# A change to a kernel

A Trainium2 kernel in raw Bass. Each change is traced through the code before it is run; then its result is given, and at the end why.

## The inputs

From the reference program:

~~~python
kernel_name = 'mk_decoder_preln_d2_seqx_r8_0bd736'
~~~

The reference program's inputs, by name, type and shape:

~~~text
x: float32 [16, 256, 128]
ctx_512: float32 [16, 64, 64]
L0_attn_in_proj_w: float32 [512, 128]
L0_attn_conv_w: float32 [256, 1, 4]
L0_attn_conv_b: float32 [256]
L0_attn_x_proj_w: float32 [40, 256]
L0_attn_dt_proj_w: float32 [256, 8]
L0_attn_dt_proj_b: float32 [256]
L0_attn_A_log: float32 [256, 16]
L0_attn_D: float32 [256]
L0_attn_out_proj_w: float32 [128, 256]
L0_attn_gate_w: float32 [8, 128]
L0_attn_w1: float32 [8, 512, 128]
L0_attn_w2: float32 [8, 128, 512]
L0_xattn_Wk: float32 [128, 128]
L0_xattn_bk: float32 [128]
L0_xattn_Wq: float32 [128, 128]
L0_xattn_bq: float32 [128]
L0_xattn_Wv: float32 [128, 128]
L0_xattn_bv: float32 [128]
L0_xattn_Wck: float32 [64, 128]
L0_xattn_bck: float32 [128]
L0_xattn_Wcq: float32 [128, 128]
L0_xattn_bcq: float32 [128]
L0_xattn_Wcv: float32 [64, 128]
L0_xattn_bcv: float32 [128]
L0_xattn_Wp: float32 [128, 128]
L0_xattn_bp: float32 [128]
L0_ffn_clip_x: float32 [1]
L0_ffn_clip_down: float32 [1]
L0_ffn_w_gate: float32 [352, 128]
L0_ffn_w_up: float32 [352, 128]
L0_ffn_w_down: float32 [128, 352]
L1_attn_w_in: float32 [128, 128]
L1_attn_w_out: float32 [128, 128]
L1_attn_w_gate: float32 [128, 128]
L1_attn_b_gate: float32 [128]
L1_attn_log_decay: float32 [64]
L1_attn_frequency: float32 [64]
L1_attn_coupling: float32 [4, 16, 16]
L1_attn_w_mlp1: float32 [512, 128]
L1_attn_b_mlp1: float32 [512]
L1_attn_w_mlp2: float32 [128, 512]
L1_attn_b_mlp2: float32 [128]
L1_attn_ln1_g: float32 [128]
L1_attn_ln1_b: float32 [128]
L1_attn_ln2_g: float32 [128]
L1_attn_ln2_b: float32 [128]
L1_xattn_ln1_g: float32 [128]
L1_xattn_ln1_b: float32 [128]
L1_xattn_ln2_g: float32 [128]
L1_xattn_ln2_b: float32 [128]
L1_xattn_a1_wq: float32 [16, 128, 32]
L1_xattn_a1_wk: float32 [16, 128, 32]
L1_xattn_a1_wv: float32 [16, 128, 32]
L1_xattn_a1_li1_w: float32 [512, 128]
L1_xattn_a1_li1_b: float32 [128]
L1_xattn_a1_lnx_g: float32 [128]
L1_xattn_a1_lnx_b: float32 [128]
L1_xattn_a1_lny_g: float32 [128]
L1_xattn_a1_lny_b: float32 [128]
L1_xattn_a1_ln3_g: float32 [128]
L1_xattn_a1_ln3_b: float32 [128]
L1_xattn_a1_li2_w: float32 [128, 512]
L1_xattn_a1_li2_b: float32 [512]
L1_xattn_a1_li3_w: float32 [512, 128]
L1_xattn_a1_li3_b: float32 [128]
L1_xattn_a2_wq: float32 [16, 128, 32]
L1_xattn_a2_wk: float32 [16, 64, 32]
L1_xattn_a2_wv: float32 [16, 64, 32]
L1_xattn_a2_li1_w: float32 [512, 128]
L1_xattn_a2_li1_b: float32 [128]
L1_xattn_a2_lnx_g: float32 [128]
L1_xattn_a2_lnx_b: float32 [128]
L1_xattn_a2_lny_g: float32 [64]
L1_xattn_a2_lny_b: float32 [64]
L1_xattn_a2_ln3_g: float32 [128]
L1_xattn_a2_ln3_b: float32 [128]
L1_xattn_a2_li2_w: float32 [128, 512]
L1_xattn_a2_li2_b: float32 [512]
L1_xattn_a2_li3_w: float32 [512, 128]
L1_xattn_a2_li3_b: float32 [128]
L1_ffn_Wr: float32 [8, 128]
L1_ffn_W1: float32 [8, 512, 128]
L1_ffn_W2: float32 [8, 128, 256]
~~~

## The kernel

This version passes the check below. Parts that the changes do not touch are left out, as marked.

~~~python
import itertools
import math
from contextlib import ExitStack
import concourse.bass as bass
from concourse import mybir
F32 = mybir.dt.float32
BF16 = mybir.dt.bfloat16
I32 = mybir.dt.int32
U32 = mybir.dt.uint32
ACT = mybir.ActivationFunctionType
ALU = mybir.AluOpType
AX_X = mybir.AxisListType.X
P = 128
NB, L = 16, 256
NT = NB * L // P
TB = L // P
C = 128
EPS = 1e-5
HOLES, BLANKS = 17, 16
def wait(eng, sem, value):
    if isinstance(value, int) and value <= 0:
        return
    eng.wait_ge(sem, value)
def turns(eng, n, first=1, last=0):
    for t in range(min(first, n)):
        yield t
# ... lines 27 to 31 left out
class Steps:
    def __init__(self, eng, sem):
        self.eng, self.sem = eng, sem
        self.base, self.n = 0, 0
        self.turn, self.per_turn, self.origin, self.peeled = None, None, None, 0
    def begin(self, turn):
        if isinstance(turn, int):
            if self.origin is None:
                self.base += self.n
            else:
                assert self.n == self.per_turn or self.n == 0, (self.n, self.per_turn)
                self.base = self.origin + turn * self.per_turn if not isinstance(self.turn, int) else self.base + self.n
            self.peeled = turn + 1
        else:
            if self.origin is None:
                self.per_turn = self.n
                self.base += self.n
                self.origin = self.base - self.peeled * self.per_turn
            assert self.n == self.per_turn, (self.n, self.per_turn)
            self.base = self.origin + turn * self.per_turn
        self.turn, self.n = turn, 0
    def done(self, ins):
        self.n += 1
        ins.then_inc(self.sem, 1)
    def sync(self):
        self.eng.wait_ge(self.sem, self.base + self.n)
    def do(self, ins):
        self.done(ins)
        self.sync()
    def hold(self, cell):
        self.sync()
        self.done(self.eng.tensor_tensor(cell[:, 1:2], cell[:, 0:1], cell[:, 0:1], ALU.add))
class Scope:
# ... lines 65 to 71 left out
    def sb(self, name, shape, dt=F32):
        return self.ctx.enter_context(self.nc.sbuf_tensor(self.prefix + name, shape, dt))
    def ps(self, name, shape, dt=F32):
        return self.ctx.enter_context(self.nc.psum_tensor(self.prefix + name, shape, dt))
    def sem(self, name):
        self.sems.append(self.nc.alloc_semaphore(name=self.prefix + name))
        return self.sems[-1]
def load_all(sp, sem, pairs):
    for dst, src in pairs:
        sp.dma_start(dst, src).then_inc(sem, 16)
    return 16 * len(pairs)
class Norm:
    def __init__(self, sc, tag, tiles):
# ... lines 85 to 90 left out
        self.var_ready = sc.sem(tag + "var_ready")
        self.rstd_ready = sc.sem(tag + "rstd_ready")
        self.power_ready = sc.sem(tag + "power_ready")
# ... lines 94 to 103 left out
    def stats(self, nc, ve, st, turn, src):
# ... lines 105 to 107 left out
        for t in range(self.tiles):
            st.done(nc.vector.bn_stats(self.stat[:, t, 0:6], src(t)))
        st.hold(self.cell)
        for t in range(self.tiles):
            st.done(nc.vector.bn_aggr(self.stat[:, t, 6:8], self.stat[:, t, 0:6]))
        st.sync()
        nc.vector.tensor_scalar(self.var[:], self.stat[:, :, 7:8], EPS, None, ALU.add).then_inc(self.var_ready, 1)
    def scaled(self, nc, ve, st, turn, src, dst):
        ve.wait_ge(self.rstd_ready, turn + 1)
        for t in range(self.tiles):
            st.done(nc.vector.tensor_scalar(dst(t), src(t), self.stat[:, t, 6:7], self.rstd[:, t, 0:1],
                                            ALU.subtract, ALU.mult))
def identity(nc, eng, ident, sem):
    eng.memset(ident, 0.0).then_inc(sem, 1)
    eng.wait_ge(sem, 1)
    eng.affine_select(out=ident, in_=ident, compare_op=ALU.not_equal, fill=1.0, base=0,
                      pattern=[[-1, ident.shape[-1]]], channel_multiplier=1).then_inc(sem, 1)
def layout1(i, np):
    w1 = i["L0_attn_w1"].reshape(8, 4, P, C)
    inp, xp = i["L0_attn_in_proj_w"], i["L0_attn_x_proj_w"]
    return {
# ... lines 129 to 135 left out
        "s1_xp_dt": xp[0:8].T.reshape(2, P, 8).transpose(1, 0, 2),
        "s1_dt": i["L0_attn_dt_proj_w"].T,
        "s1_dtb": i["L0_attn_dt_proj_b"].reshape(2, P).T,
        "s1_alog": i["L0_attn_A_log"].reshape(2, P, 16).transpose(1, 0, 2),
# ... lines 140 to 145 stand in the diff
    TAPS = 4
    with ExitStack() as ctx:
        sc = Scope(nc, ctx, "s1_")
        win = sc.sb("win", [P, 512])
# ... lines 150 to 198 left out
        names = ("weights", "zeroed", "selected", "setup", "step", "h_ready", "xn_ready", "ss_ready", "rr_ready", "turned",
# ... lines 200 to 203 left out
        S = {n: sc.sem(n) for n in names}
        block = ctx.enter_context(nc.Block())
        def rows(buf, t):
            return buf[:, TB * t:TB * t + TB, :] if isinstance(t, int) else buf[:, bass.ds(t * TB, TB), :]
        def row(buf, t, g):
# ... lines 209 to 214 left out
        LOADED = 16 * 13
        @block.sync
        def _(sp):
            pairs = [(conv[:, k, :], dram["s1_conv"][k:k + 1, :].to_broadcast([P, 256])) for k in range(TAPS)]
            pairs += [(win[:], dram["s1_win"]), (convb[:], dram["s1_convb"]), (xp_bc[:], dram["s1_xp_bc"]),
# ... lines 220 to 225 stand in the diff
            pool.memset(xnT[:, 0:TAPS - 1], 0.0).then_inc(S["zeroed"], 1)
            for c in range(2):
                pool.memset(decay[c][:, :, 0:1], 0.0).then_inc(S["zeroed"], 1)
            pool.wait_ge(S["zeroed"], 4)
            for q in range(3):
                pool.affine_select(out=sel[32 * q:32 * q + 32], in_=sel[32 * q:32 * q + 32],
                                   compare_op=ALU.not_equal, fill=1.0, base=0, pattern=[[-1, 32], [0, P]],
                                   channel_multiplier=1).then_inc(S["selected"], 1)
# ... lines 234 to 239 left out
            def front(t, s):
                norm.root(nc, pool, t)
                pool.wait_ge(S["ss_ready"], t + 1)
                st.done(nc.gpsimd.tensor_tensor(rr[:], ss[:], norm.power[:, :, 0], ALU.pow))
# ... lines 244 to 250 left out
            def split(t, s):
# ... lines 252 to 255 left out
                st.done(nc.gpsimd.tensor_tensor(bcr[:], bc[:], bc3[s][0:32, :], ALU.subtract))
                st.hold(spare)
                st.done(nc.gpsimd.tensor_copy(bc3[s][32:64, :], bcr[:]))
# ... lines 259 to 270 left out
            def root_out(t):
                pool.wait_ge(S["oss_ready"], t + 1)
                st.done(nc.gpsimd.tensor_tensor(orr[:], oss[:], norm.power[:, :, 0], ALU.pow))
# ... lines 274 to 290 left out
        def _(ac):
            ac.wait_ge(S["weights"], LOADED)
# ... lines 293 to 336 left out
        def _(pe):
            pe.wait_ge(S["weights"], LOADED)
# ... lines 339 to 421 left out
        def _(ve):
# ... lines 423 to 429 left out
            def front1(t):
                norm.rows(nc, ve, st, t, lambda g: row(xres, t, g), lambda g: h[:, g, :])
                st.sync()
                for g in range(TB):
                    ins = nc.vector.tensor_tensor_reduce(sq[:, g, :], h[:, g, :], h[:, g, :], 1.0, 0.0, ALU.mult,
                                                         ALU.add, ss[:, g:g + 1])
                    if g < TB - 1:
                        st.done(ins)
                ins.then_inc(S["ss_ready"], 1)
                ve.tensor_tensor(rows(xres, t), rows(xres, t), h[:], ALU.add)
# ... lines 440 to 458 left out
            def inputs(t, g):
# ... lines 460 to 464 left out
                for c in range(2):
                    ins = nc.vector.tensor_tensor(state[:, c, GN * g:GN * g + GN, :], bcP[g % 2][:],
                                                  du[:, c:c + 1, :].to_broadcast([P, GN, L]), ALU.mult)
                    if c == 0:
                        st.done(ins)
# ... lines 470 to 478 left out
            def outputs(t, g):
# ... lines 480 to 482 left out
                for c in range(2):
                    part = state[:, c, GN * g:GN * g + GN, :]
                    ins = nc.vector.tensor_tensor(part, part, bcP[g % 2][:], ALU.mult)
                    if c == 0:
                        st.done(ins)
                ins.then_inc(S["bc_used"], 1)
            def gate(t, s):
# ... lines 490 to 492 left out
                for c in range(2):
                    st.done(nc.vector.scalar_tensor_tensor(out=yT[:, c, :], in0=u[s][:, c, :], scalar=dskip[:, c:c + 1],
# ... lines 495 to 497 left out
            def out1(t, s):
# ... lines 499 to 502 left out
                for g in range(TB):
                    ins = nc.vector.tensor_tensor_reduce(osq[:, g, :], o[:, g, :], o[:, g, :], 1.0, 0.0, ALU.mult,
                                                         ALU.add, oss[:, g:g + 1])
                    if g < TB - 1:
                        st.done(ins)
                ins.then_inc(S["oss_ready"], 1)
            def out2(t):
                ve.wait_ge(S["orr_ready"], t + 1)
                for g in range(TB):
                    ins = nc.vector.tensor_scalar(row(x2, t, g), o[:, g, :], orr[:, g:g + 1], None, ALU.mult)
# ... lines 513 to 547 left out
def stage1(nc, xres, ident, dram):
    with ExitStack() as ctx:
        x2 = Scope(nc, ctx, "").sb("x2", [P, NT, C])
        mamba(nc, xres, x2, ident, dram)
        sparse(nc, xres, ident, dram, "m1_", False, dram["m1_store"], src=x2)
def mlp(nc, xres, ident, dram, tag, src, dst):
    G = 4
    N = NT // G
    W = G * P
    H = 4
    with ExitStack() as ctx:
        sc = Scope(nc, ctx, tag)
# ... lines 560 to 574 left out
        S = {n: sc.sem(n) for n in names}
        block = ctx.enter_context(nc.Block())
        def row(buf, t, g):
# ... lines 578 to 582 left out
        def _(sp):
            load_all(sp, S["loaded"], [(w1[:], dram[tag + "w1"]), (b1[:], dram[tag + "b1"]), (w2[:], dram[tag + "w2"]),
                                       (b2[:], dram[tag + "b2"]), (ln[:], dram[tag + "ln"])])
        @block.gpsimd
        def _(pool):
            pool.memset(ones[:], 1.0).then_inc(S["ones_ready"], 1)
            norm.setup(pool)
            for t in turns(pool, N):
                norm.root(nc, pool, t)
# ... lines 592 to 594 left out
        def _(ac):
            def turn_in(t):
                ac.wait_ge(S["turned"], t + 1)
                wait(ac, S["hidden"], t * H)
                nc.scalar.activation(xT[:], turnP[:], ACT.Identity, scale=ln[:, 0:1], bias=ln[:, 1:2]
                                     ).then_inc(S["xT_ready"], 1)
            ac.wait_ge(S["loaded"], 80)
            turn_in(0)
            for t in turns(ac, N, last=1):
                for c in range(H):
                    ac.wait_ge(S["hidden"], t * H + c + 1)
                    if c == 0:
                        wait(ac, S["out"], t)
                    nc.scalar.activation(act[:, c, :], hidP[c][:], ACT.Gelu, bias=b1[:, c:c + 1]).then_inc(S["acted"], 1)
                if not last(t):
                    turn_in(t + 1)
        @block.tensor
        def _(pe):
            pe.wait_ge(S["loaded"], 80)
            pe.wait_ge(S["ones_ready"], 1)
            def front(t):
                pe.wait_ge(S["xn_ready"], t + 1)
                wait(pe, S["xT_ready"], t)
                for g in range(G):
                    ins = nc.tensor.transpose(turnP[:, g * P:(g + 1) * P], xn[:, g, :], ident[:])
                ins.then_inc(S["turned"], 1)
            front(0)
            for t in turns(pe, N, last=1):
                pe.wait_ge(S["xT_ready"], t + 1)
                for c in range(H):
                    wait(pe, S["acted"], (t - 1) * H + c + 1)
                    nc.tensor.matmul(hidP[c][:], w1[:, c, :], xT[:], start=True, stop=True).then_inc(S["hidden"], 1)
                if not last(t):
                    front(t + 1)
                wait(pe, S["out_used"], t)
                pe.wait_ge(S["acted"], t * H + H)
                for g in range(G):
                    nc.tensor.matmul(outP[:, g, :], ones[:], b2[:], start=True, stop=False)
                    for c in range(H):
                        ins = nc.tensor.matmul(outP[:, g, :], act[:, c, g * P:g * P + P], w2[:, c, :], start=False, stop=(c == H - 1))
                ins.then_inc(S["out"], 1)
        @block.vector
        def _(ve):
            st = Steps(ve, S["step"])
            def front(t):
                st.done(nc.vector.tensor_tensor(rows(dst, t), rows(dst, t), rows(src, t), ALU.add))
                wait(ve, S["turned"], t)
                norm.rows(nc, ve, st, t, lambda g: row(src, t, g), lambda g: xn[:, g, :])
                st.sync()
                nc.vector.tensor_copy(seen[:], xn[:, 0, 0:1]).then_inc(S["xn_ready"], 1)
            front(0)
            for t in turns(ve, N, last=1):
                st.begin(t)
                if not last(t):
                    front(t + 1)
                ve.wait_ge(S["out"], t + 1)
                nc.vector.tensor_tensor(rows(dst, t), rows(dst, t), outP[:], ALU.add).then_inc(S["out_used"], 1)
class Prepare:
    def __init__(self, nc, sc, src, hat, dst, affine, twice, add_to):
# ... lines 654 to 657 left out
        self.hat_ready = sc.sem("hat_ready")
# ... lines 659 to 661 left out
    def row(self, buf, b, g):
# ... lines 663 to 669 left out
    def step(self, ve, st, b, k):
        nc, last = self.nc, k == self.norms
        if k > 0:
            read = self.src if k == 1 else self.dst
            write = self.hat if last else self.dst
            self.norm.scaled(nc, ve, st, b * self.norms + k - 1, lambda g: self.row(read, b, g), lambda g: self.row(write, b, g))
            if self.affine and k == self.norms - 1:
# ... lines 677 to 681 left out
                if self.add_to is not None:
                    st.done(nc.vector.tensor_tensor(self.rows(self.add_to, b), self.rows(self.add_to, b), mine, ALU.add))
        if not last:
            read = self.src if k == 0 else self.dst
            self.norm.stats(nc, ve, st, b * self.norms + k, lambda g: self.row(read, b, g))
# ... lines 687 to 689 left out
def attend_self(nc, ident, dram, tag, hat, base, dst, kind, D, ln, bias, src, affine=None, twice=False):
# ... lines 691 to 701 left out
    with ExitStack() as ctx:
        sc = Scope(nc, ctx, tag)
# ... lines 704 to 741 left out
        S = {n: sc.sem(n) for n in names}
        made = {n: sc.sem("made_" + n) for n in items}
        used = {n: sc.sem("used_" + n) for n in items}
        prep = Prepare(nc, sc, src, hat, base if affine else None, affine, twice, None)
        block = ctx.enter_context(nc.Block())
# ... lines 747 to 782 left out
        LOADED = 16 * len(loads)
        @block.sync
        def _(sp):
            load_all(sp, S["loaded"], loads)
        @block.gpsimd
        def _(pool):
            pool.memset(ones[:], 1.0).then_inc(S["ones_ready"], 1)
            if kind == "causal":
                pool.memset(mask16[:], 0.0).then_inc(S["masks"], 1)
                pool.wait_ge(S["masks"], 1)
                pool.affine_select(out=mask16[:], in_=mask16[:], compare_op=ALU.is_ge, fill=NEG, base=0,
                                   pattern=[[-1, P]], channel_multiplier=1).then_inc(S["masks"], 1)
            else:
# ... lines 796 to 798 left out
                pool.affine_select(out=two, in_=two, compare_op=ALU.is_gt, fill=0.0, base=0,
                                   pattern=[[0, 2], [-1, P]], channel_multiplier=1).then_inc(S["masks"], 1)
# ... lines 801 to 805 left out
            st.done(nc.gpsimd.memset(cell[:], 0.0))
# ... lines 807 to 836 left out
        def _(ac):
            ac.wait_ge(S["loaded"], LOADED)
# ... lines 839 to 917 left out
        def _(pe):
            pe.wait_ge(S["loaded"], LOADED)
# ... lines 920 to 1040 left out
        def _(ve):
# ... lines 1042 to 1085 left out
            if affine:
                ve.wait_ge(S["loaded"], LOADED)
# ... lines 1088 to 1106 left out
def attend_cross(nc, ident, dram, tag, hat, base, dst, D, ln, bias, ctx_ln, affine=None, add_to=None):
# ... lines 1108 to 1114 left out
    NSEL = 4 if WIDE else 16
    HROWS = P // NSEL
    with ExitStack() as ctx:
        sc = Scope(nc, ctx, tag)
# ... lines 1119 to 1163 left out
        S = {n: sc.sem(n) for n in names}
        made = {n: sc.sem("made_" + n) for n in items}
        used = {n: sc.sem("used_" + n) for n in items}
        prep = Prepare(nc, sc, base, hat, base, affine, False, add_to) if affine else None
        block = ctx.enter_context(nc.Block())
# ... lines 1169 to 1198 left out
        LOADED = 16 * len(loads)
        @block.sync
        def _(sp):
            load_all(sp, S["loaded"], loads)
        @block.gpsimd
        def _(pool):
# ... lines 1205 to 1209 left out
            pool.affine_select(out=sel[:], in_=sel[:], compare_op=ALU.is_ge, fill=0.0, base=0,
                               pattern=[[-HROWS, NSEL]], channel_multiplier=1).then_inc(S["sel_ready"], 1)
            pool.wait_ge(S["sel_ready"], 2)
            pool.affine_select(out=sel[:], in_=sel[:], compare_op=ALU.is_ge, fill=0.0, base=HROWS - 1,
                               pattern=[[HROWS, NSEL]], channel_multiplier=-1).then_inc(S["sel_ready"], 1)
# ... lines 1215 to 1224 left out
            def stage_in(t, s):
                wait(pool, used["T"], t - 1)
                wait(pool, made["V"], t - 1)
# ... lines 1228 to 1281 left out
        def _(ac):
            ac.wait_ge(S["loaded"], LOADED)
# ... lines 1284 to 1362 left out
        def _(pe):
            pe.wait_ge(S["loaded"], LOADED)
# ... lines 1365 to 1427 left out
            def pv(t, s, u):
                i = u % 2
                pe.wait_ge(S["probT_ready"], t * U + u + 1)
                if u == 0:
                    pe.wait_ge(used["V"], t + 1)
# ... lines 1433 to 1460 left out
        def _(ve):
            st = Steps(ve, S["step"])
            st.begin(0)
            if ctx_ln:
                ve.wait_ge(S["loaded"], LOADED)
# ... lines 1466 to 1548 left out
def stage2(nc, xres, ident, dram):
    with ExitStack() as ctx:
        hat = Scope(nc, ctx, "").sb("hat2", [P, NT, C])
        attend_self(nc, ident, dram, "s2s_", hat, xres, xres, "causal", 8, False, True, xres)
        attend_cross(nc, ident, dram, "s2c_", hat, xres, xres, 8, False, True, False)
# ... lines 1554 to 1556 left out
def stage3(nc, xres, ident, dram):
    I = 352
    MC = [P, P, I - 2 * P]
    NC = len(MC)
    G = 4
    N = NT // G
# ... lines 1563 to 1565 left out
    with ExitStack() as ctx:
        sc = Scope(nc, ctx, "s3_")
# ... lines 1568 to 1602 left out
        names = ("loaded", "filled", "flat", "step", "w_q", "w_turned", "wT", "sig_ready", "xmax_ready", "xall_ready",
                 "xq_ready", "turned", "xqT_ready", "diag_ready", "wdrow_turned", "wdrow_ready", "gate", "up", "silu_ready",
                 "hid_ready", "hmax_ready", "hall_ready", "hq_ready", "out", "out_used", "id16", "y_ready")
        S = {n: sc.sem(n) for n in names}
        block = ctx.enter_context(nc.Block())
# ... lines 1608 to 1613 left out
        def row(buf, t, g):
# ... lines 1615 to 1621 left out
        def _(sp):
            sp.wait_ge(S["filled"], 2)
            cut = lambda w: w[0:2 * P, :].rearrange("(c p) h -> p c h", p=P)
            load_all(sp, S["loaded"],
                     [(wgu[:, 0, 0:2, :], cut(dram["s3_wg"])), (wgu[:, 1, 0:2, :], cut(dram["s3_wu"])),
                      (wgu[0:MC[2], 0, 2, :], dram["s3_wg"][2 * P:I, :]),
                      (wgu[0:MC[2], 1, 2, :], dram["s3_wu"][2 * P:I, :]),
                      (wd[:], dram["s3_wd"]), (clip[:], dram["s3_clip"].to_broadcast([P, 2]))])
        @block.gpsimd
        def _(pool):
            pool.memset(wgu[:, :, 2, :], 1.0).then_inc(S["filled"], 1)
            pool.memset(ones[:], 1.0).then_inc(S["filled"], 1)
            norm.setup(pool)
            for t in turns(pool, N):
                norm.root(nc, pool, t)
            pool.wait_ge(S["xmax_ready"], 1)
            nc.gpsimd.partition_all_reduce(xall[:], xmax[:], P, bass.bass_isa.ReduceOp.max).then_inc(S["xall_ready"], 1)
            pool.wait_ge(S["hmax_ready"], 1)
            nc.gpsimd.partition_all_reduce(hall[:], hmax[:], P, bass.bass_isa.ReduceOp.max).then_inc(S["hall_ready"], 1)
        @block.scalar
        def _(ac):
            nc.scalar.activation(ident16[:], ident[:], ACT.Copy).then_inc(S["id16"], 1)
            ac.wait_ge(S["loaded"], 16 * LOADS)
            nc.scalar.activation(sig[:], clip[:], ACT.Sigmoid).then_inc(S["sig_ready"], 1)
            ac.wait_ge(S["w_turned"], 1)
            nc.scalar.activation(wguT[:].rearrange("p a c f -> p (a c f)"), turnP[0][:, 0:2 * NC * P], ACT.Copy
                                 ).then_inc(S["wT"], 1)
            ac.wait_ge(S["w_turned"], 2)
            for c in range(NC):
                ins = nc.scalar.activation(wdT[0:MC[c], c, :], turnP[1][0:MC[c], c * P:(c + 1) * P], ACT.Copy)
            ins.then_inc(S["wT"], 1)
            ac.wait_ge(S["wdrow_turned"], 1)
            nc.scalar.activation(wdrow[:], upP[:, 0, 0:C], ACT.Copy).then_inc(S["wdrow_ready"], 1)
            for t, s in pairs(ac):
                ac.wait_ge(S["turned"], t + 1)
                nc.scalar.activation(cols(xqT[:], t), turnP[s][:, 0:W], ACT.Copy).then_inc(S["xqT_ready"], 1)
            for t in turns(ac, N):
                for c, m in enumerate(MC):
                    ac.wait_ge(S["gate"], t * NC + c + 1)
                    wait(ac, S["hid_ready"], (t - 1) * NC + c + 1)
                    nc.scalar.activation(silu[0:m, c, :], gateP[0:m, c, :], ACT.Silu, scale=guscale[0:m, c:c + 1]
                                         ).then_inc(S["silu_ready"], 1)
        @block.tensor
        def _(pe):
# ... lines 1666 to 1702 left out
        def _(ve):
# ... lines 1704 to 1707 left out
            ve.wait_ge(S["filled"], 2)
            st.done(nc.vector.tensor_reduce(wmax[:, 0:2 * NC], wgu[:].rearrange("p a c h -> p (a c) h"), AX_X, ALU.max,
# ... lines 1710 to 1713 left out
            for a in range(2):
                for c in range(NC):
                    st.done(nc.vector.tensor_scalar(wgu[:, a, c, :], wgu[:, a, c, :], winv[:, a * NC + c:a * NC + c + 1], QMAX,
                                                    ALU.mult, ALU.min))
            st.done(nc.vector.tensor_scalar(wd[:], wd[:], winv[:, 2 * NC:], QMAX, ALU.mult, ALU.min))
            st.sync()
            for b in (wgu, wd):
                st.done(nc.vector.tensor_scalar(b[:], b[:], -QMAX - 1.0, ROUND, ALU.max, ALU.add))
            st.sync()
            st.done(nc.vector.tensor_scalar(wguq[:], wgu[:], -ROUND, None, ALU.add))
# ... lines 1724 to 1726 left out
            for t in turns(ve, N):
                st.begin(t)
                norm.rows(nc, ve, st, t, lambda g: row(xres, t, g), lambda g: row(xn, t, g))
# ... lines 1730 to 1753 left out
            for c, m in enumerate(MC):
                st.done(nc.vector.tensor_reduce(hmaxs[0:m, c:c + 1], hid[0:m, c, :], AX_X, ALU.max, apply_absolute_value=True))
            st.done(nc.vector.memset(hmaxs[MC[2]:P, 2:3], 0.0))
# ... lines 1757 to 1763 left out
            for t, s in pairs(ve):
                rest.begin(t)
                for c, m in enumerate(MC):
                    rest.done(nc.vector.tensor_scalar(cols(hid[0:m, c, :], t), cols(hid[0:m, c, :], t), inv[0:m, 1:2], QMAX,
                                                      ALU.mult, ALU.min))
                rest.sync()
                for c, m in enumerate(MC):
                    rest.done(nc.vector.tensor_scalar(cols(hid[0:m, c, :], t), cols(hid[0:m, c, :], t), -QMAX - 1.0, ROUND,
# ... lines 1772 to 1781 left out
                rest.do(nc.vector.tensor_tensor(rows(xres, t), rows(xres, t), y[:].rearrange("p (g c) -> p g c", g=G), ALU.add))
# ... lines 1783 to 1789 left out
def stage4(nc, xres, ident, dram):
    K = 64
    G = 4
    N = NT // G
    W = G * P
    CH = W // K
# ... lines 1796 to 1803 left out
    with ExitStack() as ctx:
        sc = Scope(nc, ctx, "s4_")
# ... lines 1806 to 1854 left out
        S = {n: sc.sem(n) for n in names}
        scratch = nc.dram_tensor("s4_scratch", (3, K, 2 * K), F32, kind="Internal").ap()
        block = ctx.enter_context(nc.Block())
# ... lines 1858 to 1863 left out
        def row(buf, t, g):
# ... lines 1865 to 1868 left out
        def _(sp):
            load_all(sp, S["loaded"], [(win[:].rearrange("p a k -> p (a k)"), dram["s4_win"]), (wout[:], dram["s4_wout"]),
                                       (wg[:], dram["s4_wg"]), (bg[:], dram["s4_bg"]), (ld[:], dram["s4_ld"]),
                                       (fr[:], dram["s4_fr"]), (w1[:], dram["s4_w1"]), (b1[:], dram["s4_b1"]),
                                       (w2[:], dram["s4_w2"]), (b2[:], dram["s4_b2"]), (ln[:], dram["s4_ln"])])
            sp.wait_ge(S["zeroed"], 2)
            for i in range(4):
                sp.dma_start(cpl[16 * i:16 * i + 16, 16 * i:16 * i + 16], dram["s4_cpl"][i]).then_inc(S["blocks"], 16)
            sp.wait_ge(S["table_ready"], 1)
            sp.dma_start(scratch.rearrange("q k i -> k q i"), table[:]).then_inc(S["table_out"], 16)
            sp.wait_ge(S["table_out"], 16)
            for part_in in range(2):
                for part_out in range(2):
                    q = (0, 1)[part_out] if part_in == 0 else (2, 0)[part_out]
                    src = bass.AP(tensor=scratch.tensor, offset=q * K * 2 * K, ap=[[1, K], [2 * K, K], [1, K]])
                    sp.dma_start(mats[part_in * K:part_in * K + K, :, part_out, :], src).then_inc(S["mats_ready"], 16)
        @block.gpsimd
        def _(pool):
            pool.memset(cpl[:], 0.0).then_inc(S["zeroed"], 1)
            pool.memset(table[:], 0.0).then_inc(S["zeroed"], 1)
            pool.memset(ones[:], 1.0).then_inc(S["ones_ready"], 1)
            pool.iota(power[:], pattern=[[1, K]], base=0, channel_multiplier=0,
                      allow_small_or_imprecise_dtypes=True).then_inc(S["powers"], 1)
            pool.memset(hand[:], 0.0).then_inc(S["hand_ready"], 1)
            for a in range(2):
                pool.wait_ge(S["hand_ready"], a + 1)
                at = a * K + K - 1
                pool.affine_select(out=hand[:], in_=hand[:], compare_op=ALU.not_equal, fill=1.0, base=-257 * at,
                                   pattern=[[1, P]], channel_multiplier=256).then_inc(S["hand_ready"], 1)
            norm_a.setup(pool)
            norm_b.setup(pool)
            pool.wait_ge(S["powers"], 1)
            pool.wait_ge(S["mag_ready"], 1)
            nc.gpsimd.tensor_tensor(magp[:], magn[:].to_broadcast([K, K]), power[:], ALU.pow).then_inc(S["magp_ready"], 1)
            for t in turns(pool, N):
                norm_a.root(nc, pool, t)
                norm_b.root(nc, pool, t)
            def stage_in(t):
                wait(pool, S["cturned"], t)
                part = carr[:, t * CH:t * CH + CH, :] if isinstance(t, int) else carr[:, bass.ds(t * CH, CH), :]
                st.hold(cell)
                nc.gpsimd.tensor_copy(cs[:], part).then_inc(S["staged"], 1)
            st = Steps(pool, S["pool_step"])
            st.begin(0)
            st.done(nc.gpsimd.memset(cell[:], 0.0))
            pool.wait_ge(S["states_out"], 8)
            stage_in(0)
            norm_b.root(nc, pool, N)
            for t in turns(pool, N, last=1):
                st.begin(t)
                if not (isinstance(t, int) and t == N - 1):
                    stage_in(t + 1)
                    norm_b.root(nc, pool, t + 1 + N)
        @block.scalar
        def _(ac):
# ... lines 1924 to 1944 left out
            def back(t):
# ... lines 1946 to 1955 left out
            back(0)
            turn_in(0)
            for t in turns(ac, N, last=1):
# ... lines 1959 to 1963 left out
                if not (isinstance(t, int) and t == N - 1):
                    back(t + 1)
                    turn_in(t + 1)
        @block.tensor
        def _(pe):
# ... lines 1969 to 2047 left out
        def _(ve):
# ... lines 2049 to 2058 left out
            for part in (PI2, PI3):
                st.do(nc.vector.scalar_tensor_tensor(out=ang[:], in0=turn[:], scalar=-part, in1=ang[:], op0=ALU.mult, op1=ALU.add))
# ... lines 2061 to 2065 left out
            for q in range(2):
                st.done(nc.vector.tensor_tensor(table[:, q, K - 1:2 * K - 1], trig[:, q, :], magp[:], ALU.mult))
            st.sync()
            st.done(nc.vector.memset(table[:, 0, K - 1:K], 1.0))
            st.done(nc.vector.memset(table[:, 1, K - 1:K], 0.0))
            st.sync()
            nc.vector.tensor_scalar(table[:, 2, :], table[:, 1, :], -1.0, None, ALU.mult).then_inc(S["table_ready"], 1)
            for t, s in pairs(ve):
                st.begin(t)
                norm_a.rows(nc, ve, st, t, lambda g: row(xres, t, g), lambda g: row(x0, t, g))
                st.sync()
                wait(ve, S["turned"], t - 1)
                norm_b.rows(nc, ve, st, t, lambda g: row(x0, t, g), lambda g: xn[s][:, g, :])
# ... lines 2079 to 2082 left out
            def front(t, s):
# ... lines 2084 to 2087 left out
                rest.done(nc.vector.tensor_tensor(rows(xres, t), rows(xres, t), x1[:], ALU.add))
# ... lines 2089 to 2095 left out
            for t in turns(ve, N, last=1):
# ... lines 2097 to 2100 left out
                nc.vector.tensor_tensor(rows(xres, t), rows(xres, t), outP[:], ALU.add).then_inc(S["out_used"], 1)
# ... lines 2102 to 2125 left out
def sparse(nc, xres, ident, dram, tag, glu, store, src=None):
    G = 4
    N = NT // G
    E = 8
    HK = 2 if glu else 4
    D = C + 2
    BIG = 3.0e38
    CAP = NB * L
# ... lines 2134 to 2141 stand in the diff
        w1 = [sc.sb(f"w1{s}", [P, 4, P]) for s in range(B)]
        w2 = [sc.sb(f"w2{s}", [P, HK, C]) for s in range(B)]
        wr = sc.sb("wr", [P, E])
        norm = Norm(sc, "n_", G) if src is None else None
        row = sc.sb("row", [P, 2, NT, D])
        xnT = [sc.sb(f"xnT{s}", [P, G * P]) for s in range(2)]
        col = sc.sb("col", [P, NT, E])
        before = sc.sb("before", [P, P])
        ones = sc.sb("ones", [P, P])
        later = sc.sb("later", [P, E, NT])
        start = sc.sb("start", [P, E, NT])
        turn_w = sc.sb("turn_w", [P, E, CAP // W])
# ... lines 2154 to 2165 left out
        base = sc.sb("base", [P, E, NT])
# ... lines 2167 to 2169 left out
        full = sc.sb("full", [P, E, CAP // W])
# ... lines 2171 to 2176 left out
        map_row = sc.sb("map_row", [P, J], I32)
        map_own = sc.sb("map_own", [P, J], I32)
        xin = [sc.sb(f"xin{s}", [P, R, D]) for s in range(B)]
        xT = [sc.sb(f"xT{s}", [P, W]) for s in range(2)]
        silu = [sc.sb(f"silu{s}", [P, 2, W]) for s in range(2)]
# ... lines 2182 to 2188 stand in the diff
        yP = [sc.ps(f"yP{s}", [P, G * P]) for s in range(2)]
        names = ("weights", "consts", "step", "tail_step", "normed", "turned", "xnT_ready", "logits", "doubled", "apart", "exped",
                 "shares", "chosen", "ranked", "idx_ready", "map_ready", "sent", "xT_turned", "xT_ready", "hidden",
                 "gated", "acted", "summed", "scaled", "added")
# ... lines 2193 to 2199 stand in the diff
            return buf[:, i, :] if isinstance(i, int) else buf[:, bass.ds(i, 1), :]
        def group(buf, t):
            return buf[:, t * G:t * G + G, :] if isinstance(t, int) else buf[:, bass.ds(t * G, G), :]
        def tiles(eng):
            for q in turns(eng, J // B, first=2, last=1):
                for s in range(B):
                    yield q * B + s, s, q, (isinstance(q, int) and q == 0 and s == 0), (
                        isinstance(q, int) and q == J // B - 1 and s == B - 1)
# ... lines 2208 to 2210 left out
        def _(sp):
            load_all(sp, S["weights"], [(wr[:], dram[tag + "wr"])])
            sp.wait_ge(S["map_ready"], 1)
            sp.wait_ge(S["sent"], 16 * 2 * NT)
            for j, s, q, first, last in tiles(sp):
                wait(sp, S["scaled"], j - B + 1)
                r = sp.value_load(entry(map_row, j), min_val=0, max_val=E * CAP + E * W - W)
                e = sp.value_load(entry(map_own, j), min_val=0, max_val=E - 1)
                sp.dma_start(xin[s][:], xs[bass.ds(r, W), :].rearrange("(r p) c -> p r c", p=P)).then_inc(came[s], 16)
                sp.dma_start(w1[s][:], dram[tag + "w1"][:, bass.ds(e, 1), :, :].rearrange("p e k h -> p (e k) h")
                             ).then_inc(came[s], 16)
                sp.dma_start(w2[s][:], dram[tag + "w2"][:, bass.ds(e, 1), :, :].rearrange("p e k c -> p (e k) c")
                             ).then_inc(came[s], 16)
            for s in range(B):
# ... lines 2225 to 2233 stand in the diff
                      allow_small_or_imprecise_dtypes=True).then_inc(S["consts"], 1)
            pool.iota(start[:], pattern=[[CAP, E], [0, NT]], base=0, channel_multiplier=0,
                      allow_small_or_imprecise_dtypes=True).then_inc(S["consts"], 1)
            pool.iota(turn_w[:], pattern=[[0, E], [W, CAP // W]], base=0, channel_multiplier=0,
                      allow_small_or_imprecise_dtypes=True).then_inc(S["consts"], 1)
            pool.iota(tile_no[:], pattern=[[1, J], [0, E]], base=0, channel_multiplier=0,
                      allow_small_or_imprecise_dtypes=True).then_inc(S["consts"], 1)
            pool.iota(row[:, :, :, C], pattern=[[CAP, 2], [P, NT]], base=0, channel_multiplier=1,
                      allow_small_or_imprecise_dtypes=True).then_inc(S["consts"], 1)
            pool.memset(ones[:], 1.0).then_inc(S["consts"], 1)
            pool.memset(later[:], 1.0).then_inc(S["consts"], 1)
            pool.memset(before[:], 0.0).then_inc(S["consts"], 1)
            pool.wait_ge(S["consts"], 8)
            pool.memset(later[:, :, 0:1], 0.0).then_inc(S["consts"], 1)
            pool.affine_select(out=before[:], in_=before[:], compare_op=ALU.is_ge, fill=1.0, base=0,
                               pattern=[[-1, P]], channel_multiplier=1).then_inc(S["consts"], 1)
            if norm:
                norm.setup(pool)
                for t in turns(pool, N):
                    norm.root(nc, pool, t)
# ... lines 2254 to 2256 left out
            pool.wait_ge(filled, 32 * BLANKS)
            for t in range(NT):
                for k in range(2):
                    nc.gpsimd.indirect_dma_start(xs, bass.IndirectOffsetOnAxis(idx[:, k, t:t + 1], 0), row[:, k, t, :],
                                                 None).then_inc(S["sent"], 16)
            for j in range(J):
                s = j % B
                pool.wait_ge(S["scaled"], j + 1)
                for i in range(R):
                    nc.gpsimd.indirect_dma_start(acc, bass.IndirectOffsetOnAxis(to[s][:, i:i + 1], 0), y[s][:, i, :], None
                                                 ).then_inc(put[s], 16)
        @block.vector
        def _(ve):
            st = Steps(ve, S["step"])
            def front(t):
                if src is None:
                    norm.rows(nc, ve, st, t, lambda g: rows(xres, t, g), lambda g: rows(row[:, 0], t, g)[..., 0:C])
                else:
                    for g in range(G):
                        st.done(nc.vector.tensor_copy(rows(row[:, 0], t, g)[..., 0:C], rows(src, t, g)))
                st.sync()
                nc.vector.tensor_copy(count[:, 0:1], ends[:, 0:1]).then_inc(S["normed"], 1)
            def route():
                ve.wait_ge(S["logits"], N)
                ve.wait_ge(S["consts"], 10)
                wide = [P, NT, E]
                st.do(nc.vector.tensor_copy(lg[:], gateP[:, 0]))
                left = lg
                for k in range(2):
                    st.do(nc.vector.tensor_reduce(top[k][:], left[:], AX_X, ALU.max))
                    st.do(nc.vector.tensor_tensor(seek[:], left[:], top[k][:].to_broadcast(wide), ALU.is_lt))
# ... lines 2288 to 2302 left out
                st.do(nc.vector.tensor_tensor(base[:], cum[:], tot[:], ALU.subtract))
                st.do(nc.vector.tensor_tensor(base[:], base[:], start[:], ALU.add))
                st.do(nc.vector.tensor_tensor(slot[:], gateP[:, 0], base[:].rearrange("p e t -> p t e"), ALU.add))
                for k in range(2):
# ... lines 2307 to 2309 left out
                    if k == 0:
                        st.done(ins)
# ... lines 2312 to 2315 left out
                nc.vector.tensor_copy(row[:, 0, :, C + 1], share[:, :, 0]).then_inc(S["shares"], 1)
                nc.vector.tensor_tensor(row[:, 1, :, C + 1], share[:, :, 0], ex[:, :, 0], ALU.mult
                                        ).then_inc(S["shares"], 1)
                st.do(nc.vector.tensor_tensor(full[:], cum[:, :, NT - 1:NT].to_broadcast([P, E, CAP // W]), turn_w[:], ALU.is_gt))
# ... lines 2320 to 2328 left out
                st.do(nc.vector.scalar_tensor_tensor(out=place[:], in0=owner[:], scalar=float(CAP), in1=place[:],
# ... lines 2330 to 2337 left out
            def gate(j, s):
                ve.wait_ge(S["gated"], j + 1)
                wait(ve, S["summed"], j - 1)
                halves = hidP[s % 2][:].rearrange("p (h c) n -> p h c n", c=2)
                nc.vector.tensor_tensor(act[s % 2][:], halves[:, :, 0, :], silu[s % 2][:], ALU.mult
                                        ).then_inc(S["acted"], 1)
            def scale(j, s, q):
                ve.wait_ge(S["summed"], j + 1)
                wait(ve, put[s], q * 16 * R)
                st.done(nc.vector.tensor_copy(to[s][:], xin[s][:, :, C]))
                for i in range(R):
                    ins = nc.vector.tensor_scalar(y[s][:, i, :], yP[s % 2][:, i * C:i * C + C],
                                                  xin[s][:, i, C + 1:C + 2], None, ALU.mult)
                    if i < R - 1:
                        st.do(ins)
                ins.then_inc(S["scaled"], 1)
            st.do(nc.vector.memset(ends[:], 0.0))
# ... lines 2355 to 2359 left out
            for j, s, q, first, last in tiles(ve):
# ... lines 2361 to 2364 left out
                if not last:
                    turn_in(j + 1, (s + 1) % B, q)
                if glu:
                    gate(j, s)
                if not first:
# ... lines 2370 to 2378 stand in the diff
        @block.scalar
        def _(ac):
            for j in turns(ac, N // 2):
                for s in range(2):
                    t = j * 2 + s
                    ac.wait_ge(S["turned"], t + 1)
                    wait(ac, S["logits"], t - 1)
                    nc.scalar.activation(xnT[s][:], turnP[s][:], ACT.Copy).then_inc(S["xnT_ready"], 1)
                    nc.scalar.activation(group(row[:, 1], t)[..., 0:C], group(row[:, 0], t)[..., 0:C], ACT.Copy
                                         ).then_inc(S["doubled"], 1)
            ac.wait_ge(S["apart"], 1)
            nc.scalar.activation(ex[:], ex[:], ACT.Exp).then_inc(S["exped"], 1)
            for j, s, q, first, last in tiles(ac):
                ac.wait_ge(S["hidden"], j + 1)
                if glu:
                    wait(ac, S["acted"], j - 1)
                    halves = hidP[s % 2][:].rearrange("p (h c) n -> p h c n", c=2)
                    nc.scalar.activation(silu[s % 2][:], halves[:, :, 1, :], ACT.Silu).then_inc(S["gated"], 1)
                else:
                    wait(ac, S["summed"], j - 1)
                    nc.scalar.activation(act[s % 2][:], hidP[s % 2][:], ACT.Gelu).then_inc(S["acted"], 1)
        @block.tensor
        def _(pe):
            pe.wait_ge(S["weights"], 16)
            for t in range(N):
# ... lines 2404 to 2406 left out
                for g in range(G):
                    ins = nc.tensor.transpose(turnP[s][:, g * P:(g + 1) * P], row[:, 0, t * G + g, 0:C], ident[:])
                ins.then_inc(S["turned"], 1)
                pe.wait_ge(S["xnT_ready"], t + 1)
                for g in range(G):
                    ins = nc.tensor.matmul(gateP[:, 0, t * G + g, :], xnT[s][:, g * P:(g + 1) * P], wr[:], start=True,
                                           stop=True)
                ins.then_inc(S["logits"], 1)
            pe.wait_ge(S["chosen"], 1)
            pe.wait_ge(S["consts"], 10)
            nc.tensor.matmul(gateP[:, 0], before[:], both[:], start=True, stop=True)
            nc.tensor.matmul(gateP[:, 1], ones[:], both[:], start=True, stop=True).then_inc(S["ranked"], 1)
            def turn(j, s, q):
                pe.wait_ge(came[s], 48 * q + 48)
                wait(pe, S["xT_ready"], j - 1)
                for i in range(R):
                    ins = nc.tensor.transpose(turnP[s % 2][:, i * P:i * P + P], xin[s][:, i, 0:C], ident[:])
# ... lines 2424 to 2430 left out
            def out(j, s):
                pe.wait_ge(S["acted"], j + 1)
                wait(pe, S["scaled"], j - 1)
                for i in range(R):
# ... lines 2435 to 2440 left out
            for j, s, q, first, last in tiles(pe):
                if not last:
                    turn(j + 1, (s + 1) % B, q if s < B - 1 else q + 1)
                hid(j, s)
                if not first:
                    out(j - 1, (s - 1) % B)
            out(J - 1, (J - 1) % B)
def stage5(nc, xres, ident, dram):
    with ExitStack() as ctx:
        sc = Scope(nc, ctx, "s5_")
# ... lines 2451 to 2453 left out
        attend_self(nc, ident, dram, "s5a_", hat, x, xo, "after", 32, True, False, xres,
                    affine=(dram["s5ln1_g"], dram["s5ln1_b"]), twice=True)
        mlp(nc, xres, ident, dram, "s5m_", xo, x)
        attend_cross(nc, ident, dram, "s5c_", hat, x, xo, 32, True, False, True,
                     affine=(dram["s5ln2_g"], dram["s5ln2_b"]), add_to=xres)
        mlp(nc, xres, ident, dram, "s5n_", xo, xres)
# ... lines 2460 to 2464 left out
def stage6(nc, xres, ident, dram):
    sparse(nc, xres, ident, dram, "m6_", True, dram["m6_store"])
# ... lines 2467 to 2477 left out
def build(nc, dram, out):
    with ExitStack() as ctx:
        sc = Scope(nc, ctx, "")
        xres = sc.sb("xres", [P, NT, C])
        ident = sc.sb("ident", [P, P])
        came = sc.sem("came")
        ready = sc.sem("ready")
        gone = sc.sem("gone")
        blank = sc.sb("blank", [P, HOLES, C + 2])
        blanked = sc.sem("blanked")
        filled = sc.sem("filled")
# ... lines 2489 to 2501 stand in the diff
                sp.wait_ge(came, 16)
            @block.gpsimd
            def _(pool):
                pool.memset(blank[:], 0.0).then_inc(blanked, 1)
                pool.wait_ge(blanked, 1)
                pool.iota(blank[:, :, C], pattern=[[1, HOLES]], base=2 * NB * L, channel_multiplier=HOLES,
                          allow_small_or_imprecise_dtypes=True).then_inc(blanked, 1)
                identity(nc, pool, ident[:], ready)
        for stage in STAGES:
            stage(nc, xres, ident, dram)
        with nc.Block() as block:
            @block.sync
            def _(sp):
                sp.dma_start(out.rearrange("(t p) c -> p t c", p=P), xres[:]).then_inc(gone, 16)
                sp.wait_ge(gone, 16)
def kernel(**inputs):
# ... lines 2518 to 2522 left out
    arrays, dram = {}, {}
    for name, a in laid.items():
        a = np.ascontiguousarray(a)
        arrays["in_" + name] = a
        dram[name] = nc.dram_tensor("in_" + name, a.shape, mybir.dt.from_np(a.dtype), kind="ExternalInput").ap()
    out = nc.dram_tensor("out", (NB * L, C), F32, kind="ExternalOutput").ap()
# ... lines 2529 to 2531 left out
~~~

## The check

Each version is built for the chip and then run in the instruction-level simulator with its race detector on. The run must end, and the outputs must be finite and agree with the reference within bounds. A version can fail by a data race, a semaphore race, a deadlock, NaN or inf, wrong values, a read of memory that it has not written, or a refusal by the build. The simulator fills memory that was never written with NaN and refuses most reads of bytes that still belong to an earlier tile.

## Change 1, to the kernel above

~~~diff
--- before.py
+++ after.py
@@ -140,6 +140,11 @@
         "s1_d": i["L0_attn_D"].reshape(2, P).T,
         "s1_out": i["L0_attn_out_proj_w"].T.reshape(2, P, C).transpose(1, 0, 2),
     }
+def fill_blanks(sp, xs, blank, blanked, filled):
+    sp.wait_ge(blanked, 2)
+    for k, b in itertools.product(range(2), range(BLANKS)):
+        part = xs[k][b * P * HOLES:(b + 1) * P * HOLES, :].rearrange("(p n) c -> p n c", p=P)
+        sp.dma_start(part, blank[:]).then_inc(filled, 16)
 def mamba(nc, xres, x2, ident, dram):
     NS, GN = 16, 4
     NG = NS // GN
@@ -220,6 +225,8 @@
                       (xp_dt[:], dram["s1_xp_dt"]), (dtw[:], dram["s1_dt"]), (dtb[:], dram["s1_dtb"]),
                       (alog[:], dram["s1_alog"]), (dskip[:], dram["s1_d"]), (wout[:], dram["s1_out"])]
             assert load_all(sp, S["weights"], pairs) == LOADED
+            sp.wait_ge(S["weights"], LOADED)
+            fill_blanks(sp, *dram["blank"])
         @block.gpsimd
         def _(pool):
             pool.memset(sel[:], 0.0).then_inc(S["zeroed"], 1)
@@ -2134,8 +2141,7 @@
     R = 2
     W = R * P
     J = CAP * 2 // W + E
-    B = 4
-    V = 2
+    B = 8
     xs, acc, filled = store
     with ExitStack() as ctx:
         sc = Scope(nc, ctx, tag)
@@ -2182,7 +2188,7 @@
         act = [sc.sb(f"act{s}", [P, HK, W]) for s in range(2)]
         to = [sc.sb(f"to{s}", [P, R], U32) for s in range(B)]
         y = [sc.sb(f"y{s}", [P, R, C]) for s in range(B)]
-        back = [sc.sb(f"back{s}", [P, 2, G, C]) for s in range(2)]
+        back = row[:, :, :, 0:C]
         turnP = [sc.ps(f"turnP{s}", [P, G * P]) for s in range(2)]
         hidP = [sc.ps(f"hidP{s}", [P, 4, W]) for s in range(2)]
         gateP = hidP[0][:, 0:2, :].rearrange("p k (t e) -> p k t e", e=E)
@@ -2193,7 +2199,7 @@
         S = {n: sc.sem(n) for n in names}
         came = [sc.sem(f"came{s}") for s in range(B)]
         put = [sc.sem(f"put{s}") for s in range(B)]
-        fetched = [sc.sem(f"fetched{s}") for s in range(2)]
+        fetched = [sc.sem(f"fetched{t}") for t in range(N)]
         block = ctx.enter_context(nc.Block())
         def rows(buf, t, g):
             i = t * G + g
@@ -2225,9 +2231,8 @@
                 sp.wait_ge(put[s], 16 * R * (J // B))
             halves = acc[0:2 * CAP, :].rearrange("(k n p) c -> p k n c", k=2, p=P)
             for t in range(N):
-                wait(sp, S["added"], t - 1)
                 for k in range(2):
-                    sp.dma_start(back[t % 2][:, k], halves[:, k, t * G:t * G + G, :]).then_inc(fetched[t % 2], 16)
+                    sp.dma_start(back[:, k, t * G:t * G + G], halves[:, k, t * G:t * G + G, :]).then_inc(fetched[t], 16)
         @block.gpsimd
         def _(pool):
             pool.iota(col[:], pattern=[[0, NT], [1, E]], base=0, channel_multiplier=0,
@@ -2370,9 +2375,9 @@
                     scale(j - 1, (s - 1) % B, q if s > 0 else q - 1)
             scale(J - 1, (J - 1) % B, (J - 1) // B)
             for t in range(N):
-                ve.wait_ge(fetched[t % 2], 32 * (t // 2 + 1))
+                ve.wait_ge(fetched[t], 32)
                 for k in range(2):
-                    ins = nc.vector.tensor_tensor(group(xres, t), group(xres, t), back[t % 2][:, k], ALU.add)
+                    ins = nc.vector.tensor_tensor(group(xres, t), group(xres, t), back[:, k, t * G:t * G + G], ALU.add)
                     if k == 0:
                         st.do(ins)
                 ins.then_inc(S["added"], 1)
@@ -2489,13 +2494,8 @@
         xs = [nc.dram_tensor(f"sorted{k}", (BLANKS * P * HOLES, C + 2), F32).ap() for k in range(2)]
         acc = nc.dram_tensor("parts", (2 * NB * L + P * HOLES, C), F32).ap()
         dram["m1_store"], dram["m6_store"] = (xs[0], acc, filled), (xs[1], acc, filled)
+        dram["blank"] = (xs, blank, blanked, filled)
         with nc.Block() as block:
-            @block.scalar
-            def _(ac):
-                ac.wait_ge(blanked, 2)
-                for k, b in itertools.product(range(2), range(BLANKS)):
-                    part = xs[k][b * P * HOLES:(b + 1) * P * HOLES, :].rearrange("(p n) c -> p n c", p=P)
-                    ac.dma_start(part, blank[:]).then_inc(filled, 16)
             @block.sync
             def _(sp):
                 sp.dma_start(xres[:], dram["x"].rearrange("(t p) c -> p t c", p=P)).then_inc(came, 16)
~~~

### Trace

1. Hunks in order.
 - `fill_blanks`: new helper. It waits `blanked` >= 2, then issues 32 DMAs from `blank` into `xs[0]` and `xs[1]`, each adding 16 to `filled`.
 - `mamba`, sync engine: waits `weights` >= LOADED, then calls the helper with `dram["blank"]`.
 - `sparse`: `B` goes 4 to 8, `V` is dropped. This widens `w1`, `w2`, `xin`, `to`, `y`, `came` and `put`.
 - `back` becomes a view of `row`, columns 0:C.
 - `fetched` becomes N semaphores.
 - The sync fetch loop loses its wait on `added`.
 - The vector tail waits `fetched[t]` >= 32 and reads the view.
 - `build`: the scalar fill block goes, and `dram["blank"]` is set.

2. Fill arguments. The tuple `(xs, blank, blanked, filled)` matches the parameters `xs, blank, blanked, filled`. `blank` is written by the pool memset, then after `wait_ge(blanked, 1)` by the iota, which brings `blanked` to 2. The new `sp.wait_ge(blanked, 2)` covers both. `blank` and both semaphores live in the outer scope of `build`, so later scopes cannot reuse those bytes.

3. Does `filled` still reach its target? 2 * 16 DMAs * 16 = 512, and the consumer waits `filled` >= `32 * BLANKS` = 512. That is the full count, so no partial completion can satisfy it. The removed scalar code had one wait, on `blanked`, and the helper keeps it. The scatter into `xs` comes after `pool.wait_ge(filled, 32 * BLANKS)`. Stage 1 calls `mamba` before `sparse`, so the fills are issued before that wait.

4. The `weights` wait on sync: pairs are 4 conv taps plus win, convb, xp_bc, xp_dt, dtw, dtb, alog, dskip and wout, 13 in all, so 208 = LOADED. It ends. Other engines wait for the same value, and no later increment is printed.

5. Tile loop with B = 8. CAP = 4096, W = 256, J = 32 + 8 = 40, J // B = 5 with no remainder. Turns 0 and 1 are peeled, 2 and 3 are middle turns, 4 is last. At j=0..7, `wait(sp, S["scaled"], j - B + 1)` is at most 0 and is skipped. At j=8 it waits 1, so tile 0 has been scaled before slot 0 is reloaded. At j=20 (q=2, s=4) it waits 13, tile 12 scaled, same slot. At j=39 it waits 32, tile 31 scaled. The scale of a tile follows its output matmuls through `summed`, so w1, w2 and xin of that slot are free.

6. Counts on `came`: three DMAs of 16 per visit, and `turn` waits `48 * q + 48`. At j=7 (s=7, q=0) the call is `turn(8, 0, 1)`, waiting `came[0]` >= 96: two visits, right. At s=7, q=3 it is `turn(32, 0, 4)`, waiting 240 = 5 visits. The next group on a slot is issued only after `scaled`, so increments of two visits do not mix.

7. Counts on `put`: R = 2 scatters per tile, 32 per visit. `scale` waits `q * 32` before it rewrites `to[s]` and `y[s]`. The final call is `scale(39, 7, 4)`, waiting 128, four earlier visits. Sync finally waits `16 * R * (J // B)` = 160 for each of 8 slots. Parity: `s % 2` with B = 8 still alternates, 7 to 0 included, so the PSUM pairs are used as before.

8. `Steps`: with peeled = 2, `origin` = base - 2 * per_turn. Turn 0 lacks one `scale`, turn 1 has all eight, so a middle turn matches turn 1. The line that calls `begin` in the tile loop is left out. Whether `V` is named in an omitted line also cannot be settled; no printed line uses it as a variable.

9. Sync registers: `value_load` twice per tile, with 8 tiles per traced turn and four traced turns, gives 64 loads in place of 32 per `sparse`. The Trainium skill does not say how many registers there are or when they are released. No printed line settles this, so it stays a risk.

10. Space per partition in the stage 1 call. Growth per slot is w1 2048 + w2 2048 + xin 1040 + y 1024 + to 8 = 6168, times 4 = 24672, less old `back` 8192, net 16480. Large items after the change: xres 16384, x2 16384, blank 8840, ident 512, row 33280, xnT 4096, w1 and w2 32768, xin 8320, y 8192, to 64, xT 2048, silu 4096, act 8192. Together these are 143176 bytes. The printed tables add about 4.6 KB, and the routing temporaries are mostly 1 KB each. The SBUF page gives about 208 KiB usable, so roughly 60 KB remain for them. Semaphores grow by 4 + 4 + 6 = 14.

11. `back` aliases `row`. Who still reads or writes `row` columns 0:C when the fetch starts? The scatters read it as DMAs. Sync waits `sent` >= `16 * 2 * NT` = 1024, the full total, before its tile loop. PE transposes finish before `logits`, which `route` waits for, and `map_ready` follows. The scalar copy reads half 0 and writes half 1. Its wait by pool would stand in omitted lines, but the scatters of half 1 need that data already. The share writes touch column C + 1 only, outside the view. Each DMA destination is [P, 4, 128] with row step 130, unit innermost and partitions from dim 0: legal.

12. Is the dropped `added` wait needed? It protected two alternating buffers. Now t=0 writes tiles 0:4 and t=7 writes 28:32, all disjoint, and each is read once. `fetched[t]` gets exactly 2 * 16 = 32, the awaited total. The reader sees both halves landed, and `st.do` still orders the two adds into xres.

13. DRAM `acc`: more scatters can be in flight. Real token rows are distinct. Blank rows carry 8192 + (row mod 2176). Can two tails meet? Expert starts differ by 4096, which is 1920 mod 2176, or -256. If expert e+1's tail tile has index one above expert e's, both tails name the same dump rows. With tail indices 3 and 4 the tiles are 5 apart. With B = 4 the `put` wait ordered such tiles; with B = 8 tiles up to 7 apart are unordered. Both writes are zeros if their products are finite: blank rows have gate column 0.0, so y is 0. No row >= 8192 is read back, since `halves` stops at `2 * CAP`. Values are therefore safe. Whether the overlap occurs depends on the routing counts, and whether it counts as a race depends on how scattered rows are tracked. This does not close fully.

14. Weighing. The counts for fills, slots, puts and fetches all agree, and space holds. The riskiest new access is the fetch into `row`, closed by `sp.wait_ge(S["sent"], 16 * 2 * NT)`. What remains are the possible dump-row overlap of step 13, the register growth of step 9 and the unseen use of `V`. None is certain. The forecast is a pass, with a data race on `acc` as the leading alternative.

Verdict before the run: it passes the check (chance of passing: 69 in 100).

### Result

The version failed with a data race.

~~~text
RaceCondition: Single-core race (core 0)
WRITE(parts) without proper synchronization with prior op WRITE(parts) that updates m1_put5 to 48, but this WRITE only waited on m1_put5 >= 32 since its last clear or decrement (16 increments before that are not counted). Both are SDMA packets (numbered per (queue, engine) ring, over the whole run, in the order their producers registered them): prior is packet #90 on SWDGE queue 0 (qPoolDynamic) engine 11; current is packet #100 on SWDGE queue 0 (qPoolDynamic) engine 11: same ring (engine 11), but no packet from #90 up to (not including) #100 carries DMB or WB, and a bit on the later packet it [cut]
Prior Instruction I-3552 :  PL DMACopy out=[dt.float32@parts_set:[[128, 10368], [1, 128]]] in=[dt.float32@m1_y5_set:[[256, 128], [1, 128]], dt.uint32@m1_to5_set:[[2, 128], [1, 1]], R[Pool_last_index_3550]] queue=qPoolDynamic mode=Copy oob_is_err=True cce_op=AluOpType.bypass single_packet=False ant_dge_precooked=False  update:S[m1_put5]+=16
Current Instruction I-3587 :  PL DMACopy out=[dt.float32@parts_set:[[128, 10368], [1, 128]]] in=[dt.float32@m1_y2_set:[[256, 128], [1, 128]], dt.uint32@m1_to2_set:[[2, 128], [1, 1]], R[Pool_last_index_3585]] queue=qPoolDynamic mode=Copy oob_is_err=True cce_op=AluOpType.bypass single_packet=False ant_dge_precooked=False  update:S[m1_put2]+=16
~~~

## Trying a fix

Step 13 found this: prior `m1_put5` at 48 is tile 13's first scatter; current `m1_put2` is likely tile 18, ordered only behind `m1_put5` >= 32, tile 5. The message is cut. `B = 8` set it off; pool must again await tile j - 4 on `put`, keeping eight slots.

~~~diff
--- before.py
+++ after.py
@@ -2268,4 +2268,5 @@
                 s = j % B
                 pool.wait_ge(S["scaled"], j + 1)
+                wait(pool, put[(j - 4) % B], 16 * R * ((j - 4) // B + 1))
                 for i in range(R):
                     nc.gpsimd.indirect_dma_start(acc, bass.IndirectOffsetOnAxis(to[s][:, i:i + 1], 0), y[s][:, i, :], None
~~~

Before tile 18, pool now awaits `put[6]` >= 64, and one tile earlier `put[5]` >= 64, so tile 13 has landed. Each awaited total is full and the slot's next increments come from tile j + 4, after the wait, so neither deadlock nor a semaphore race follows. Tiles up to three apart stay unordered, as in the passing kernel. Both `sparse` calls are covered. The main risk is a fault hidden later, such as in the fetch into `row`. Chance of passing: 86 in 100.

The patched version passed the check.

The run confirms that ordering each tile behind tile j - 4 removes the reported race, and the check reports no other fault; the patched version was not run on a chip. It cures this fault and keeps `B = 8`, but gives up overlap between scatters four to seven tiles apart. Tails with indices 0 and 1, or 1 and 2, in neighbouring experts could still meet two or three tiles apart, unordered, as before the change; their dump rows need separating.

## Why change 1 failed

Within one ring, a later packet's write comes after an earlier packet's read, but not after an earlier write, and nothing is ordered across engines. Sharing the Pool queue therefore protects no dump row. The message does not name the rows: that tiles 13 and 18 are tails sharing dump rows is inferred from step 13, and the lines that build the tile map are left out. Before the change, `wait(ve, put[s], q * 16 * R)` in `scale` supplied the order through slot reuse every four tiles. By the code a chip would likely keep right values: both writes are zeros, and `halves` stops at `2 * CAP`.

The trace in hindsight. Step 13 found the place and its arithmetic holds. It went wrong in leaving the matter at "Whether the overlap occurs depends on the routing counts, and whether it counts as a race depends on how scattered rows are tracked".

The first half could be estimated. There are 2 * 4096 = 8192 routed rows over 8 experts, about 1024 each, or four tiles of 256. A count just under 1024 followed by one just over it in the next expert gives the colliding pair of tail indices, and seven neighbouring expert pairs offer the chance. Counts that close to 1024 make the i=1 halves meet; for i=0 halves of such a pair to meet, the first expert must hold fewer than 896 rows and the second fewer than 1152.

The second half should have been weighed against the stated check, which fails a version for a data race and makes no exception for DRAM. Equal zero values do not excuse it: "Values are therefore safe" answered a question about results, not about ordering.

Step 14 then called this "None is certain" and forecast a pass, with a data race on `acc` only as the leading alternative. Its "The riskiest new access is the fetch into `row`" was wrong: the scatters into `acc` were the greater risk. The patched version passed with the larger ring, the fetch into `row` and the moved fills all in place, so the sums of steps 3, 5, 6, 7 and 12 are not what failed.

To carry over. When a change deepens a ring of slots whose DMA writes can name the same bytes, work out how far apart such writes lie: the slot wait orders only those at least as far apart as the ring is deep, and closer ones need another wait or separate rows. Harmless equal values do not make unordered DMA writes pass a race detector.
